# A change to a kernel

A Trainium2 kernel in raw Bass. Each change is traced through the code before it is run; then its result is given, and at the end why.

## The inputs

From the reference program:

~~~python
kernel_name = 'mk_adj_seq_d1_adj_r2_a7f8b7'
~~~

The reference program's inputs, by name, type and shape:

~~~text
x: float32 [8, 1024, 256]
adj: float32 [8, 1024, 1024]
L0_gnn_Wq: float32 [256, 256]
L0_gnn_bq: float32 [256]
L0_gnn_Wk: float32 [256, 256]
L0_gnn_bk: float32 [256]
L0_gnn_Wv: float32 [256, 256]
L0_gnn_bv: float32 [256]
L0_gnn_Wo: float32 [256, 256]
L0_gnn_bo: float32 [256]
L0_gnn_gamma: float32 [256]
L0_gnn_beta: float32 [256]
~~~

## The kernel

This version passes the check below. Parts that the changes do not touch are left out, as marked.

~~~python
from contextlib import ExitStack
import concourse.bass as bass
from concourse import mybir
F32 = mybir.dt.float32
F32R = mybir.dt.float32r
ALU = mybir.AluOpType
ACT = mybir.ActivationFunctionType
P = 128
B, N, D, H = 8, 1024, 256, 8
DK = D // H
DC = D // P
SCALE = float(DK) ** -0.5
LN_EPS = 1e-05
ADJ_MIN = 1e-08
NEVER = 3.0e38
HALVES = 2
TOK = N // HALVES
TT = TOK // P
OUTS = 6
QT = 2
PAIR = QT * P
PAIRS = B * N // PAIR
PPB = N // PAIR
UNITS = H * QT
QUADS = 2
QH = H // QUADS
KT = N // P
HK = KT // 2
AHEAD = 3
EXP_AHEAD = 2
LSLOTS = 4
LOG_STEPS = (11, 14)
GROUPS = P // DK
K_PART = [0, 1, 0, 1]
Q_PART = [0, 0, 1, 1]
HALF = UNITS // QUADS
TURNED_HEADS = (0, 4)
PV_STEPS = {1: (0, 1, 2, 3), 4: (4, 5, 6, 7), 9: (0, 1, 2, 3), 13: (4, 5, 6, 7)}
INV_STEP = 5
OUT_STEP = 10
PROJ_STEPS = (6, 8, 15)
OUTS_PAIR = len(PROJ_STEPS)
SPLIT_STEP = 3
assert OUTS_PAIR * PPB == OUTS * HALVES
STATS_STEPS = (12, 13)
SCALAR_TAKES_A = (3, 6, 7, 9, 14)
def unit(j):
    return 2 * (j // 4) + j % 2, (j % 4) // 2
def turned(j):
    return unit(j)[0] in TURNED_HEADS
RING = 3
def bank_uses(g):
    has_prev, has_cur, projecting = g > 0, g < PAIRS, g < PAIRS - PPB
    order = []
    for j in range(UNITS):
        if has_cur and not turned(j):
            order.append(("a", j))
        if j == INV_STEP and has_prev:
            order.append(("inv", 1))
        if j == HALF + INV_STEP and has_cur:
            order.append(("inv", 0))
        if j - OUT_STEP in range(QT) and has_prev:
            order.append(("out", j - OUT_STEP))
        if j in PROJ_STEPS and projecting:
            order.append(("proj", PROJ_STEPS.index(j)))
        if has_cur and not turned(j):
            order.append(("b", j))
    return order
def evacuator(item):
    return "vector" if item[0] == "a" and item[1] not in SCALAR_TAKES_A else "scalar"
RING_ORDER = [(g, item) for g in range(PAIRS + 1) for item in bank_uses(g)]
PLACE = {entry: n for n, entry in enumerate(RING_ORDER)}
EVACS = {"vector": [0], "scalar": [0]}
for _g, _item in RING_ORDER:
    for _engine, _counts in EVACS.items():
        _counts.append(_counts[-1] + (_item[0] in "ab" and evacuator(_item) == _engine))
def evacuated(g, item, engine):
    return EVACS[engine][PLACE[g, item] + 1]
def bank_of(g, item):
    return PLACE[g, item] % RING
def graph_attention(nc, x, xT, adj, wqT, wkT, wvT, woT, bq, bk, bv, bo, gamma, beta, out):
    x_rows = x.rearrange("b t d -> (b t) d")
    adj_rows = adj.rearrange("b q k -> (b q) k")
    out_rows = out.rearrange("b t d -> (b t) d")
    q_dram = nc.dram_tensor("q_parts", (2 * D, B * N), F32, kind="Internal").ap()
    k_dram = nc.dram_tensor("k_parts", (2 * D, B * N), F32, kind="Internal").ap()
    v_dram = nc.dram_tensor("v_scratch", (B * N, D), F32, kind="Internal").ap()
    q_store = q_dram.rearrange("(l m p) t -> p m l t", l=2, m=DC)
    k_store = k_dram.rearrange("(l m p) t -> p m l t", l=2, m=DC)
    with ExitStack() as ctx:
        def sb(name, shape, dt=F32, scope=ctx):
            return scope.enter_context(nc.sbuf_tensor(name, shape, dt))
        def sem(name):
            return ctx.enter_context(nc.semaphore(name))
# ... lines 95 to 103 left out
        minus_half = sb("minus_half", [P, QT])
        k_stack = sb("k_stack", [P, H, N], F32R)
        q_stack = [sb(f"q_stack{q}", [P, QH, PAIR], F32R) for q in range(QUADS)]
        v_sb = sb("v_sb", [P, QUADS, KT, P])
        w_hi = [sb(f"w_hi{i}", [P, DC, D], F32R) for i in range(3)]
        w_lo = [sb(f"w_lo{i}", [P, DC, D], F32R) for i in range(3)]
        x_raw = sb("x_raw", [P, DC, TOK])
        x_hi = sb("x_hi", [P, DC, TOK], F32R)
        x_lo = sb("x_lo", [P, DC, TOK], F32R)
        turned_probs = sb("turned_probs", [P, GROUPS, KT, QT, DK])
        proj_out = [sb(f"proj_out{s}", [P, 2, TOK], F32R) for s in range(2)]
        adj_in = [sb(f"adj_in{t}", [P, N]) for t in range(QT)]
        log_adj = [sb(f"log_adj{t}", [P, N]) for t in range(QT)]
        neg_logits = [sb(f"neg_logits{s}", [P, N]) for s in range(LSLOTS)]
        neg_max = [sb(f"neg_max{s}", [P, 1]) for s in range(LSLOTS)]
        row_sum = [sb(f"row_sum{q}", [P, QT, QH]) for q in range(QUADS)]
        inv_sum = [sb(f"inv_sum{q}", [P, QT, QH]) for q in range(QUADS)]
        inv_wide = [sb(f"inv_wide{q}", [P, QT, QH, DK]) for q in range(QUADS)]
        inv_bcast = [sb(f"inv_bcast{q}", [P, PAIR]) for q in range(QUADS)]
        attn_T = [sb(f"attn_T{q}", [P, PAIR]) for q in range(QUADS)]
# ... lines 124 to 136 left out
        probs_T = [sb(f"probs_T{q}", [P, QH, KT, PAIR]) for q in range(QUADS)]
        with nc.psum_tensor("proj", [P, OUTS, TOK], F32) as proj:
            pass
        score = [ctx.enter_context(nc.psum_tensor(f"score{s}", [P, N], F32)) for s in range(2)]
        ring = [ctx.enter_context(nc.psum_tensor(f"ring{s}", [P, TOK], F32)) for s in range(RING)]
        attn = ctx.enter_context(nc.psum_tensor("attn", [P, TOK], F32))
# ... lines 143 to 156 left out
        stored = [sem(f"stored{s}") for s in range(2)]
        k_loaded = [sem(f"k_loaded{i}") for i in range(H // 2)]
        q_loaded = [sem(f"q_loaded{q}") for q in range(QUADS)]
        v_loaded = [sem(f"v_loaded{q}") for q in range(QUADS)]
        adj_loaded = [sem(f"adj_loaded{t}") for t in range(QT)]
        x_loaded = sem("x_loaded")
        adj_clipped = sem("adj_clipped")
        log_adj_ready = sem("log_adj_ready")
        scores_ready = sem("scores_ready")
        logits_ready = sem("logits_ready")
        probs_ready = sem("probs_ready")
        half_a_ready = sem("half_a_ready")
        half_b_ready = sem("half_b_ready")
        vector_evac = sem("vector_evac")
        scalar_evac = sem("scalar_evac")
        turned_ready = sem("turned_ready")
        regrouped = sem("regrouped")
        inv_ready = sem("inv_ready")
        inv_widened = sem("inv_widened")
        pv_done = sem("pv_done")
        inv_broadcast = sem("inv_broadcast")
        inv_copied = sem("inv_copied")
        attn_ready = sem("attn_ready")
        out_proj_ready = sem("out_proj_ready")
        x_bo_ready = sem("x_bo_ready")
        resid_ready = sem("resid_ready")
        bn_step = sem("bn_step")
        stats_ready = sem("stats_ready")
        ln_step = sem("ln_step")
        normed_ready = sem("normed_ready")
        out_stored = sem("out_stored")
        def over_pairs(body):
            for g in range(PAIRS):
                b, i = divmod(g, PPB)
                body(g, b, i, g > 0, True, g < PAIRS - 1, b < B - 1)
            body(PAIRS, B, 0, True, False, False, False)
        def regroups(g, head):
            return len(TURNED_HEADS) * g + TURNED_HEADS.index(head) + 1
        def straight_units(g, j):
            return (UNITS - QT * len(TURNED_HEADS)) * g + sum(not turned(x) for x in range(j + 1))
        def turned_units(g, j):
            return QT * len(TURNED_HEADS) * g + sum(turned(x) for x in range(j + 1))
        block = ctx.enter_context(nc.Block())
        @block.sync
        def _(sp):
            def load_weights(i, w):
                sp.dma_start(w_raw[i][:], w.rearrange("(c p) n -> p c n", p=P)).then_inc(weights_in[i], 16)
            def load_x(raw, b, h):
                sp.dma_start(raw[:], xT.rearrange("b (c p) t -> p b c t", p=P)
                             [:, bass.ds(b, 1), :, h * TOK:(h + 1) * TOK].rearrange("p o c t -> p (o c) t")).then_inc(xT_loaded[h], 16)
# ... lines 207 to 216 left out
            sp.dma_start(wo[:], woT.rearrange("(c p) n -> p c n", p=P)).then_inc(consts_in, 16)
            def load_k(i, b):
                for gr in range(GROUPS):
                    row = K_PART[gr] * D + 2 * i * DK
                    sp.dma_start(k_stack[gr * DK:(gr + 1) * DK, 2 * i:2 * i + 2, :].bitcast(F32),
                                 k_dram[row:row + 2 * DK, bass.ds(b * N, N)]
                                 .rearrange("(h d) t -> d h t", h=2)).then_inc(k_loaded[i], 16)
            def load_q(q, g):
                for gr in range(GROUPS):
                    row = Q_PART[gr] * D + q * P
                    sp.dma_start(q_stack[q][gr * DK:(gr + 1) * DK, :, :].bitcast(F32),
                                 q_dram[row:row + P, bass.ds(g * PAIR, PAIR)]
                                 .rearrange("(h d) t -> d h t", h=QH)).then_inc(q_loaded[q], 16)
            def load_v(q, b):
                sp.dma_start(v_sb[:, q], v_dram[bass.ds(b * N, N), q * P:(q + 1) * P]
                             .rearrange("(k p) d -> p k d", p=P)).then_inc(v_loaded[q], 16)
            def load_adj(t, g):
                sp.dma_start(adj_in[t][:], adj_rows[bass.ds(g * PAIR + t * P, P), :]).then_inc(adj_loaded[t], 16)
            def regroup(g, head):
                last = max(j for j in range(UNITS) if unit(j)[0] == head)
                quad = head // QH
                if g > 0:
                    sp.wait_ge(pv_done, QUADS * (g - 1) + quad + 1)
                sp.wait_ge(turned_ready, turned_units(g, last))
                placed = probs_T[quad][:, head % QH].rearrange("p k q -> p (k q)").rearrange(
                    "p (i n) -> p i n", i=GROUPS)
                for i in range(GROUPS):
                    for gr in range(GROUPS):
                        sp.dma_start(placed[gr * DK:(gr + 1) * DK, i, :],
                                     turned_probs[i * DK:(i + 1) * DK, gr].rearrange("p k t r -> p (k t r)")
                                     ).then_inc(regrouped, 16)
            def store_first(dst, src, h, done):
                sp.wait_ge(proj_done, done)
                for m in range(DC):
                    sp.dma_start(dst[:, m, :, h * TOK:(h + 1) * TOK],
                                 src[h][:, m].bitcast(F32)).then_inc(first_stored, 16)
            load_adj(0, 0)
            load_adj(1, 0)
            sp.wait_ge(x_lo_ready, 1)
            load_x(x_raw, 1, 0)
# ... lines 257 to 259 left out
            sp.wait_ge(first_stored, 16 * 6)
            load_k(0, 0)
            load_q(0, 0)
            store_first(q_store, q_out, 1, 8)
            load_k(1, 0)
            load_q(1, 0)
            load_k(2, 0)
            for t in range(QT):
                sp.wait_ge(log_adj_ready, t + 1)
                load_adj(t, 1)
            load_k(3, 0)
            sp.wait_ge(first_stored, 16 * 8)
            def store_projection(g, b, i, n):
                h, o = i // 2, OUTS_PAIR * (i % 2) + n
                sp.wait_ge(proj_done, OUTS * (HALVES * (b + 1) + h) + o + 1)
                token = (b + 1) * N + h * TOK
                if o < 4:
                    dst = (k_store if o < 2 else q_store)[:, o % DC, :, bass.ds(token, TOK)]
                    src = proj_out[o % 2][:].bitcast(F32)
                else:
                    dst = v_dram[bass.ds(token + (o - 4) * 2 * P, 2 * P), :].rearrange("(k p) d -> p k d", p=P)
                    src = proj_out[o % 2][:, 0, :].bitcast(F32).rearrange("p (k d) -> p k d", k=2)
                sp.dma_start(dst, src).then_inc(stored[o % 2], 16)
            def wait_stored(b, counts):
                for buf in range(2):
                    sp.wait_ge(stored[buf], 16 * (HALVES * 3 * b + counts[buf]))
            def attend(g, b, i, has_prev, has_cur, has_next, projecting):
                if not has_cur:
                    store_out(g - 2)
                    store_out(g - 1)
                    return
                last_of_batch = i == PPB - 1
                if projecting and i % 2 == 0 and not (isinstance(g, int) and g == 0):
                    h = i // 2
                    sp.wait_ge(x_lo_ready, HALVES * (b + 1) + h)
                    sp.wait_ge(proj_ready, OUTS * (HALVES * b + h + 1))
                    load_x(x_raw, b + 1, h)
                if i == 0 and has_prev:
                    wait_stored(b, (0, 0))
                    sp.wait_ge(pv_done, QUADS * g - 1)
                    load_v(0, b)
                if last_of_batch and has_next:
                    wait_stored(b, (5, 4))
                    sp.wait_ge(scores_ready, UNITS * g + 4)
                    load_k(0, b + 1)
                regroup(g, 0)
                if has_next:
                    sp.wait_ge(scores_ready, UNITS * g + HALF)
                    load_q(0, g + 1)
                    if last_of_batch:
                        load_k(1, b + 1)
                if not (isinstance(g, int) and g < 2):
                    store_out(g - 2)
                if projecting:
                    store_projection(g, b, i, 0)
                if i == 0 and has_prev:
                    sp.wait_ge(pv_done, QUADS * g)
                    load_v(1, b)
                if last_of_batch and has_next:
                    sp.wait_ge(scores_ready, UNITS * g + 12)
                    load_k(2, b + 1)
                if projecting:
                    store_projection(g, b, i, 1)
                regroup(g, 4)
                if has_prev:
                    sp.wait_ge(resid_ready, QT * g)
                sp.dma_start(x_bo[:], x_rows[bass.ds(g * PAIR, PAIR), :]
                             .rearrange("(s p) d -> p s d", p=P)).then_inc(x_loaded, 16)
                if has_next:
                    sp.wait_ge(scores_ready, UNITS * g + UNITS)
                    load_q(1, g + 1)
                    if last_of_batch:
                        load_k(3, b + 1)
                if projecting or i < PPB - 2:
                    for t in range(QT):
                        sp.wait_ge(log_adj_ready, QT * g + QT + t + 1)
                        load_adj(t, g + 2)
                if projecting:
                    store_projection(g, b, i, 2)
            def store_out(g):
                sp.wait_ge(normed_ready, g + 1)
                sp.dma_start(out_rows[bass.ds(g * PAIR, PAIR), :].rearrange("(s p) d -> p s d", p=P),
                             normed[:]).then_inc(out_stored, 16)
            over_pairs(attend)
            sp.wait_ge(out_stored, 16 * PAIRS)
        @block.tensor
        def _(pe):
            def channel_projection(bank, hi, lo, o):
                w, m = o // 2, o % DC
                terms = [(wp, xp, c) for c in range(DC)
                         for wp, xp in ((w_hi, hi), (w_hi, lo), (w_lo, hi))]
                for s, (wp, xp, c) in enumerate(terms):
                    mm = nc.tensor.matmul(bank, wp[w][:, c, m * P:(m + 1) * P], xp[:, c, :],
                                          start=(s == 0), stop=(s == len(terms) - 1))
                mm.then_inc(proj_ready, 1)
            def value_projection(bank, hi, lo, o):
                for half in range(2):
                    t = 2 * (o - 4) + half
                    terms = [(xp, wp, c) for c in range(DC)
                             for xp, wp in ((hi, w_hi), (lo, w_hi), (hi, w_lo))]
                    for s, (xp, wp, c) in enumerate(terms):
                        mm = nc.tensor.matmul(bank[:, half * D:(half + 1) * D],
                                              xp[:, c, t * P:(t + 1) * P], wp[2][:, c, :],
                                              start=(s == 0), stop=(s == len(terms) - 1))
                mm.then_inc(proj_ready, 1)
            first_x = ((x_hi, x_lo), (x_hi1, x_lo1))
            for h in range(HALVES):
                pe.wait_ge(x_hi_ready, h + 1)
                pe.wait_ge(x_lo_ready, h + 1)
                for o in range(4):
                    if h == 0:
                        pe.wait_ge(w_hi_ready, o // 2 + 1)
                        pe.wait_ge(w_lo_ready, o // 2 + 1)
                    else:
                        pe.wait_ge(proj_done, o + 1)
                    channel_projection(proj[:, o, :], *first_x[h], o)
            pe.wait_ge(w_hi_ready, 3)
            pe.wait_ge(w_lo_ready, 3)
            for h in range(HALVES):
                for o in (4, 5):
                    if h == 1:
                        pe.wait_ge(proj_done, 8 + o - 3)
                    value_projection(proj[:, o, :], *first_x[h], o)
            pe.wait_ge(proj_done, OUTS * HALVES)
            pe.wait_ge(ident_ready, 1)
            pe.wait_ge(consts_in, 16 * 4)
            def scores(g, b, j, first):
                head, t = unit(j)
                quad = j // HALF
                if j % HALF == 0:
                    pe.wait_ge(q_loaded[quad], 16 * GROUPS * (g + 1))
                if j % 4 == 0:
                    pe.wait_ge(k_loaded[j // 4], 16 * GROUPS * (b + 1))
                if not (first and j < 2):
                    pe.wait_ge(logits_ready, UNITS * g + j - 1)
                for n in range(2):
                    mm = nc.tensor.matmul(score[j % 2][:, n * TOK:(n + 1) * TOK],
                                          q_stack[quad][:, head % QH, t * P:(t + 1) * P],
                                          k_stack[:, head, n * TOK:(n + 1) * TOK], start=True, stop=True)
                mm.then_inc(scores_ready, 1)
            def ring_free(g, item):
                k = PLACE[g, item] - RING
                if k < 0:
                    return
                old_g, old = RING_ORDER[k]
                if old[0] == "out":
                    pe.wait_ge(resid_ready, QT * (old_g - 1) + old[1] + 1)
                elif old[0] == "inv":
                    pe.wait_ge(inv_copied, QUADS * (old_g - old[1]) + old[1] + 1)
                elif old[0] == "proj":
                    pe.wait_ge(proj_done, OUTS_PAIR * old_g + OUTS * HALVES + old[1] + 1)
                elif evacuator(old) == "vector":
                    pe.wait_ge(vector_evac, evacuated(old_g, old, "vector"))
                else:
                    pe.wait_ge(scalar_evac, evacuated(old_g, old, "scalar"))
            def transposes(g, j, half):
                bank = ring[bank_of(g, ("ab"[half], j))]
                for k in range(HK):
                    kt = half * HK + k
                    mm = nc.tensor.transpose(bank[:, k * P:(k + 1) * P],
                                             neg_logits[j % LSLOTS][:, kt * P:(kt + 1) * P], ident[:])
                mm.then_inc(half_b_ready if half else half_a_ready, 1)
            def values(g, b, quad, kt):
                if kt in (0, HK):
                    last = ("b" if kt else "a", HALF * quad + HALF - 1)
                    pe.wait_ge(vector_evac, evacuated(g, last, "vector"))
                    pe.wait_ge(scalar_evac, evacuated(g, last, "scalar"))
                if kt == 0:
                    for head in range(quad * QH, quad * QH + QH):
                        if head in TURNED_HEADS:
                            pe.wait_ge(regrouped, 16 * GROUPS * GROUPS * regroups(g, head))
                    if not isinstance(b, int) or b > 0:
                        pe.wait_ge(v_loaded[quad], 16 * b)
                    if not (isinstance(g, int) and g == 0 and quad == 0):
                        pe.wait_ge(attn_ready, QUADS * g + quad)
                for hh in range(QH):
                    if quad * QH + hh in TURNED_HEADS:
                        probs = probs_T[quad][:, hh].rearrange("p k q -> p (k q)").rearrange(
                            "p (i k t r) -> p k t i r", i=GROUPS, k=KT, t=QT)[:, kt]
                    else:
                        probs = probs_T[quad][:, hh, kt, :]
                    mm = nc.tensor.matmul(attn[hh * DK:(hh + 1) * DK, 0:PAIR],
                                          v_sb[:, quad, kt, hh * DK:(hh + 1) * DK],
                                          probs, start=(kt == 0), stop=(kt == KT - 1))
                if kt == KT - 1:
                    mm.then_inc(pv_done, 1)
            def broadcast_inverse(g, quad):
                pe.wait_ge(inv_widened, QUADS * g + quad + 1)
                for t in range(QT):
                    mm = nc.tensor.transpose(ring[bank_of(g + quad, ("inv", quad))][:, t * P:(t + 1) * P],
                                             inv_wide[quad][:, t, :, :].rearrange("p h d -> p (h d)"), ident[:])
                mm.then_inc(inv_broadcast, 1)
            def output_projection(g, t):
                if t == 0:
                    pe.wait_ge(attn_ready, QUADS * g + QUADS)
                for quad in range(QUADS):
                    mm = nc.tensor.matmul(ring[bank_of(g + 1, ("out", t))][:, 0:D], attn_T[quad][:, t * P:(t + 1) * P],
                                          wo[:, quad, :], start=(quad == 0), stop=(quad == QUADS - 1))
                mm.then_inc(out_proj_ready, 1)
            for j in range(AHEAD):
                scores(0, 0, j, True)
            def attend(g, b, i, has_prev, has_cur, has_next, projecting):
                first = not has_prev
                for j in range(UNITS):
# ... lines 464 to 468 left out
                    if has_cur and not turned(j):
                        pe.wait_ge(probs_ready, UNITS * g + j + 1)
                        ring_free(g, ("a", j))
                        transposes(g, j, 0)
# ... lines 473 to 486 left out
                    if j in PROJ_STEPS and projecting:
                        n = PROJ_STEPS.index(j)
                        h, o = i // 2, OUTS_PAIR * (i % 2) + n
                        if o == 0:
                            pe.wait_ge(x_hi_ready, HALVES * (b + 1) + h + 1)
                            pe.wait_ge(x_lo_ready, HALVES * (b + 1) + h + 1)
                        ring_free(g, ("proj", n))
                        (channel_projection if o < 4 else value_projection)(
# ... lines 495 to 500 left out
        def _(act):
            nc.scalar.preload_act_table_set("natural_log_exp_and_others")
            def split_weights(i):
                act.wait_ge(weights_in[i], 16)
                nc.scalar.activation(w_hi[i][:], w_raw[i][:], ACT.Copy,
                                     scale=SCALE if i == 1 else 1.0).then_inc(w_hi_ready, 1)
            def split_x(raw, b, h):
                act.wait_ge(xT_loaded[h], 16 * (b + 1))
                if b > 0:
                    act.wait_ge(proj_ready, OUTS * (HALVES * b + h))
                nc.scalar.activation((x_hi1 if raw is x_raw1 else x_hi)[:], raw[:], ACT.Copy).then_inc(x_hi_ready, 1)
            split_weights(0)
            split_x(x_raw, 0, 0)
            split_weights(1)
            split_weights(2)
            act.wait_ge(biases_in, 16 * 3)
            act.wait_ge(bias_scaled, 1)
            split_x(x_raw1, 0, 1)
            def high_part(dst, bank, ready, o):
                act.wait_ge(proj_ready, ready)
                nc.scalar.activation(dst, bank, ACT.Identity,
                                     bias=(bk_col if o < 2 else bqs_col)[:, o % DC:o % DC + 1]).then_inc(proj_hi_done, 1)
            for h in range(HALVES):
                for o in range(4):
                    high_part((k_out if o < 2 else q_out)[h][:, o % DC, 0, :], proj[:, o, :], 4 * h + o + 1, o)
            def log_adjacency(g, t):
                act.wait_ge(adj_clipped, QT * g + t + 1)
                nc.scalar.activation(log_adj[t][:], adj_in[t][:], ACT.Ln).then_inc(log_adj_ready, 1)
            def exponential(g, j):
                head, t = unit(j)
                act.wait_ge(logits_ready, UNITS * g + j + 1)
                nc.scalar.activation(neg_logits[j % LSLOTS][:], neg_logits[j % LSLOTS][:], ACT.Exp,
                                     bias=neg_max[j % LSLOTS][:], scale=-1.0,
                                     accum_out=row_sum[j // HALF][:, t, head % QH:head % QH + 1]
                                     ).then_inc(probs_ready, 1)
            for j in range(EXP_AHEAD):
                log_adjacency(0, j)
                exponential(0, j)
            def copy_inverse(g, quad):
                act.wait_ge(inv_broadcast, QUADS * g + quad + 1)
                nc.scalar.copy(inv_bcast[quad][:], ring[bank_of(g + quad, ("inv", quad))][:, 0:PAIR]).then_inc(inv_copied, 1)
            def attend(g, b, i, has_prev, has_cur, has_next, projecting):
                for j in range(UNITS):
                    if has_next and j in LOG_STEPS:
                        t = LOG_STEPS.index(j)
                        act.wait_ge(logits_ready, UNITS * g + 14 + 2 * t)
                        log_adjacency(g + 1, t)
                    if has_cur:
                        if j + EXP_AHEAD < UNITS:
                            exponential(g, j + EXP_AHEAD)
                        elif has_next:
                            exponential(g + 1, j + EXP_AHEAD - UNITS)
                        head, t = unit(j)
                        if j == 0 and not has_prev:
                            act.wait_ge(first_stored, 16 * 8)
                        if j % HALF == 0 and has_prev:
                            act.wait_ge(pv_done, QUADS * g + j // HALF - 1)
                    if projecting and i % 2 == 0 and j == SPLIT_STEP:
                        split_x(x_raw, b + 1, i // 2)
                    for half in range(2):
# ... lines 561 to 564 left out
                        if half == 1 and j in PROJ_STEPS and projecting:
                            n = PROJ_STEPS.index(j)
                            h, o = i // 2, OUTS_PAIR * (i % 2) + n
                            if o < 4:
                                if not (isinstance(b, int) and b == 0 and i == 0 and o < 2):
                                    act.wait_ge(stored[o % 2], 16 * (3 * (HALVES * b + h) + o // 2))
                                high_part(proj_out[o % 2][:, 0, :], ring[bank_of(g, ("proj", n))][:, :],
                                          OUTS * (HALVES * (b + 1) + h) + o + 1, o)
                        use = ("ab"[half], j)
                        if has_cur and not turned(j) and evacuator(use) == "scalar":
                            act.wait_ge(half_b_ready if half else half_a_ready, straight_units(g, j))
                            nc.scalar.copy(probs_T[j // HALF][:, head % QH, half * HK:(half + 1) * HK, t * P:(t + 1) * P],
                                           ring[bank_of(g, use)][:, :].rearrange("p (k q) -> p k q", k=HK)
# ... lines 578 to 580 left out
        def _(dve):
            def split_weights(i):
                dve.wait_ge(w_hi_ready, i + 1)
                nc.vector.scalar_tensor_tensor(w_lo[i][:], w_raw[i][:], SCALE if i == 1 else 1.0,
                                               w_hi[i][:].bitcast(F32), ALU.mult, ALU.subtract).then_inc(w_lo_ready, 1)
            def split_x(raw, b, h):
                n = HALVES * b + h
                dve.wait_ge(x_hi_ready, n + 1)
                hi, lo = (x_hi1, x_lo1) if raw is x_raw1 else (x_hi, x_lo)
                nc.vector.tensor_tensor(lo[:], raw[:], hi[:].bitcast(F32), ALU.subtract).then_inc(x_lo_ready, 1)
            split_weights(0)
            split_x(x_raw, 0, 0)
            split_weights(1)
            split_weights(2)
            dve.wait_ge(biases_in, 16 * 3)
            nc.vector.tensor_scalar(bqs_col[:], bq_col[:], SCALE, None, ALU.mult).then_inc(bias_scaled, 1)
            dve.wait_ge(bias_scaled, 1)
            split_x(x_raw1, 0, 1)
            def low_part(dst, hi, bank, n, o):
                dve.wait_ge(proj_hi_done, 4 * n + o + 1)
                nc.vector.scalar_tensor_tensor(dst, bank, (bk_col if o < 2 else bqs_col)[:, o % DC:o % DC + 1],
                                               hi.bitcast(F32), ALU.add, ALU.subtract).then_inc(proj_done, 1)
            def values_out(dst, bank, ready):
                dve.wait_ge(proj_ready, ready)
                nc.vector.tensor_tensor(dst, bank.rearrange("p (s q d) -> p s q d", s=2, q=QUADS),
                                        bv_row[:].rearrange("p (q d) -> p q d", q=QUADS).unsqueeze(1)
                                        .broadcast_to([P, 2, QUADS, P]), ALU.add).then_inc(proj_done, 1)
            for h in range(HALVES):
                for o in range(4):
                    dst = (k_out if o < 2 else q_out)[h]
                    low_part(dst[:, o % DC, 1, :], dst[:, o % DC, 0, :], proj[:, o, :], h, o)
            for h in range(HALVES):
                for o in (4, 5):
                    kt = TT * h + 2 * (o - 4)
                    values_out(v_sb[:, :, kt:kt + 2, :].rearrange("p q s d -> p s q d"), proj[:, o, :], 8 + 2 * h + o - 3)
            def logits(g, j):
                head, t = unit(j)
                if j in (0, 2):
                    dve.wait_ge(log_adj_ready, QT * g + t + 1)
                dve.wait_ge(scores_ready, UNITS * g + j + 1)
                back_g, back_j = (g, j - LSLOTS) if j >= LSLOTS else (g - 1, j - LSLOTS + UNITS)
                if back_g >= 0 and turned(back_j):
                    dve.wait_ge(turned_ready, turned_units(back_g, back_j))
                nc.vector.tensor_tensor_reduce(neg_logits[j % LSLOTS][:], score[j % 2][:], log_adj[t][:], -1.0,
                                               NEVER, ALU.add, ALU.min,
                                               neg_max[j % LSLOTS][:]).then_inc(logits_ready, 1)
            for j in range(AHEAD):
                logits(0, j)
            def turn(g, j):
                head, t = unit(j)
                dve.wait_ge(probs_ready, UNITS * g + j + 1)
                if t == 0 and regroups(g, head) > 1:
                    dve.wait_ge(regrouped, 16 * GROUPS * GROUPS * (regroups(g, head) - 1))
                nc.vector.transpose(turned_probs[:, :, :, t, :].rearrange("p g k r -> p k g r"),
                                    neg_logits[j % LSLOTS][:].rearrange("p (k g r) -> p k g r", k=KT, g=GROUPS)
                                    ).then_inc(turned_ready, 1)
            def inverse(g, quad):
                dve.wait_ge(probs_ready, UNITS * g + 8 * quad + 8)
                nc.vector.reciprocal(inv_sum[quad][:], row_sum[quad][:]).then_inc(inv_ready, 1)
            def normalise(g, quad):
                dve.wait_ge(pv_done, QUADS * g + quad + 1)
                dve.wait_ge(inv_copied, QUADS * g + quad + 1)
                nc.vector.tensor_tensor(attn_T[quad][:], attn[:, 0:PAIR], inv_bcast[quad][:],
                                        ALU.mult).then_inc(attn_ready, 1)
            def residual(g, t, first):
                dve.wait_ge(out_proj_ready, QT * g + t + 1)
                if t == 0:
                    dve.wait_ge(x_bo_ready, g + 1)
                    if not first:
                        dve.wait_ge(normed_ready, g)
                nc.vector.tensor_tensor(resid[:, t, :], ring[bank_of(g + 1, ("out", t))][:, 0:D], x_bo[:, t, :],
                                        ALU.add).then_inc(resid_ready, 1)
            def statistics(g, t):
                dve.wait_ge(resid_ready, QT * g + t + 1)
                nc.vector.bn_stats(stats[:, t, :], resid[:, t, :]).then_inc(bn_step, 1)
            def mean_variance(g):
                dve.wait_ge(bn_step, QT * g + QT)
                for t in range(QT):
                    nc.vector.bn_aggr(mean_var[:, t, :], stats[:, t, :]).then_inc(stats_ready, 1)
            def attend(g, b, i, has_prev, has_cur, has_next, projecting):
                for j in range(UNITS):
                    if j % HALF == 0 and has_prev:
                        normalise(g - 1, j // HALF)
                    if has_cur:
                        head, t = unit(j)
                        for half in range(2):
                            use = ("ab"[half], j)
                            if j == 0 and not has_prev and half == 0:
                                dve.wait_ge(first_stored, 16 * 8)
                            if j % HALF == 0 and has_prev and half == 0:
                                dve.wait_ge(pv_done, QUADS * g + j // HALF - 1)
                            if not turned(j) and evacuator(use) == "vector":
                                dve.wait_ge(half_b_ready if half else half_a_ready, straight_units(g, j))
                                nc.vector.tensor_copy(probs_T[j // HALF][:, head % QH, half * HK:(half + 1) * HK, t * P:(t + 1) * P],
                                                      ring[bank_of(g, use)][:, :].rearrange("p (k q) -> p k q", k=HK)
# ... lines 676 to 685 left out
                    if j in PROJ_STEPS and projecting:
# ... lines 687 to 691 left out
                        else:
                            dve.wait_ge(stored[o % 2], 16 * (3 * (HALVES * b + h) + o // 2))
                            values_out(buf[:, 0, :].bitcast(F32).rearrange("p (s q d) -> p s q d", s=2, q=QUADS),
                                       bank, OUTS * (HALVES * (b + 1) + h) + o + 1)
# ... lines 696 to 705 left out
        def _(pool):
# ... lines 707 to 713 left out
            def clip(g):
                for t in range(QT):
                    pool.wait_ge(adj_loaded[t], 16 * (g + 1))
                    nc.gpsimd.tensor_scalar(adj_in[t][:], adj_in[t][:], ADJ_MIN, None, ALU.max).then_inc(adj_clipped, 1)
            clip(0)
            def layer_norm(g, first):
# ... lines 720 to 738 left out
            def widen(g, quad):
                pool.wait_ge(inv_ready, QUADS * g + quad + 1)
                nc.gpsimd.tensor_copy(inv_wide[quad][:], inv_sum[quad][:].unsqueeze(3)
                                      .broadcast_to([P, QT, QH, DK])).then_inc(inv_widened, 1)
            def attend(g, b, i, has_prev, has_cur, has_next, projecting):
                if has_next:
                    clip(g + 1)
                if has_cur:
                    widen(g, 0)
                if has_cur:
                    pool.wait_ge(x_loaded, 16 * (g + 1))
                    nc.gpsimd.tensor_tensor(x_bo[:], x_bo[:], bo_row[:].unsqueeze(1).broadcast_to([P, QT, D]),
                                            ALU.add).then_inc(x_bo_ready, 1)
                    widen(g, 1)
                if has_prev:
                    layer_norm(g - 1, isinstance(g, int) and g == 1)
            over_pairs(attend)
def kernel(x, adj, L0_gnn_Wq, L0_gnn_bq, L0_gnn_Wk, L0_gnn_bk, L0_gnn_Wv, L0_gnn_bv, L0_gnn_Wo, L0_gnn_bo,
# ... lines 757 to 769 left out
    args = {name: nc.dram_tensor(name, a.shape, mybir.dt.from_np(a.dtype), kind="ExternalInput").ap()
            for name, a in arrays.items()}
    out = nc.dram_tensor("out", x.shape, F32, kind="ExternalOutput").ap()
# ... lines 773 to 776 left out
~~~

## The check

Each version is built for the chip and then run in the instruction-level simulator with its race detector on. The run must end, and the outputs must be finite and agree with the reference within bounds. A version can fail by a data race, a semaphore race, a deadlock, NaN or inf, wrong values, a read of memory that it has not written, or a refusal by the build. The simulator fills memory that was never written with NaN and refuses most reads of bytes that still belong to an earlier tile.

## Change 1, to the kernel above

~~~diff
--- before.py
+++ after.py
@@ -29,12 +29,13 @@
 AHEAD = 3
 EXP_AHEAD = 2
 LSLOTS = 4
-LOG_STEPS = (11, 14)
+LOG_STEPS = (10, 14)
 GROUPS = P // DK
 K_PART = [0, 1, 0, 1]
 Q_PART = [0, 0, 1, 1]
 HALF = UNITS // QUADS
 TURNED_HEADS = (0, 4)
+TURNED_SLOTS = 3
 PV_STEPS = {1: (0, 1, 2, 3), 4: (4, 5, 6, 7), 9: (0, 1, 2, 3), 13: (4, 5, 6, 7)}
 INV_STEP = 5
 OUT_STEP = 10
@@ -43,9 +44,9 @@
 SPLIT_STEP = 3
 assert OUTS_PAIR * PPB == OUTS * HALVES
 STATS_STEPS = (12, 13)
-SCALAR_TAKES_A = (3, 6, 7, 9, 14)
+VECTOR_TAKES_A = (4, 6, 12, 14)
 def unit(j):
-    return 2 * (j // 4) + j % 2, (j % 4) // 2
+    return QH * (j // HALF) + j % QH, j % HALF // QH
 def turned(j):
     return unit(j)[0] in TURNED_HEADS
 RING = 3
@@ -67,7 +68,7 @@
             order.append(("b", j))
     return order
 def evacuator(item):
-    return "vector" if item[0] == "a" and item[1] not in SCALAR_TAKES_A else "scalar"
+    return "vector" if item[0] == "a" and item[1] in VECTOR_TAKES_A else "scalar"
 RING_ORDER = [(g, item) for g in range(PAIRS + 1) for item in bank_uses(g)]
 PLACE = {entry: n for n, entry in enumerate(RING_ORDER)}
 EVACS = {"vector": [0], "scalar": [0]}
@@ -110,7 +111,7 @@
         x_raw = sb("x_raw", [P, DC, TOK])
         x_hi = sb("x_hi", [P, DC, TOK], F32R)
         x_lo = sb("x_lo", [P, DC, TOK], F32R)
-        turned_probs = sb("turned_probs", [P, GROUPS, KT, QT, DK])
+        turned_probs = [sb(f"turned_probs{s}", [P, GROUPS, KT, DK]) for s in range(TURNED_SLOTS)]
         proj_out = [sb(f"proj_out{s}", [P, 2, TOK], F32R) for s in range(2)]
         adj_in = [sb(f"adj_in{t}", [P, N]) for t in range(QT)]
         log_adj = [sb(f"log_adj{t}", [P, N]) for t in range(QT)]
@@ -170,7 +171,7 @@
         vector_evac = sem("vector_evac")
         scalar_evac = sem("scalar_evac")
         turned_ready = sem("turned_ready")
-        regrouped = sem("regrouped")
+        regrouped = [sem(f"regrouped{s}") for s in range(TURNED_SLOTS)]
         inv_ready = sem("inv_ready")
         inv_widened = sem("inv_widened")
         pv_done = sem("pv_done")
@@ -190,8 +191,8 @@
                 b, i = divmod(g, PPB)
                 body(g, b, i, g > 0, True, g < PAIRS - 1, b < B - 1)
             body(PAIRS, B, 0, True, False, False, False)
-        def regroups(g, head):
-            return len(TURNED_HEADS) * g + TURNED_HEADS.index(head) + 1
+        def in_place(n):
+            return 16 * GROUPS * GROUPS * ((n - 1) // TURNED_SLOTS + 1)
         def straight_units(g, j):
             return (UNITS - QT * len(TURNED_HEADS)) * g + sum(not turned(x) for x in range(j + 1))
         def turned_units(g, j):
@@ -232,19 +233,21 @@
                              .rearrange("(k p) d -> p k d", p=P)).then_inc(v_loaded[q], 16)
             def load_adj(t, g):
                 sp.dma_start(adj_in[t][:], adj_rows[bass.ds(g * PAIR + t * P, P), :]).then_inc(adj_loaded[t], 16)
-            def regroup(g, head):
-                last = max(j for j in range(UNITS) if unit(j)[0] == head)
-                quad = head // QH
+            def regroup(g, j):
+                if not turned(j):
+                    return
+                head, t = unit(j)
+                n = turned_units(g, j)
                 if g > 0:
-                    sp.wait_ge(pv_done, QUADS * (g - 1) + quad + 1)
-                sp.wait_ge(turned_ready, turned_units(g, last))
-                placed = probs_T[quad][:, head % QH].rearrange("p k q -> p (k q)").rearrange(
-                    "p (i n) -> p i n", i=GROUPS)
+                    sp.wait_ge(pv_done, QUADS * (g - 1) + j // HALF + 1)
+                sp.wait_ge(turned_ready, n)
+                placed = probs_T[j // HALF][:, head % QH].rearrange("p k q -> p (k q)").rearrange(
+                    "p (i t n) -> p i t n", i=GROUPS, t=QT)
                 for i in range(GROUPS):
                     for gr in range(GROUPS):
-                        sp.dma_start(placed[gr * DK:(gr + 1) * DK, i, :],
-                                     turned_probs[i * DK:(i + 1) * DK, gr].rearrange("p k t r -> p (k t r)")
-                                     ).then_inc(regrouped, 16)
+                        sp.dma_start(placed[gr * DK:(gr + 1) * DK, i, t, :],
+                                     turned_probs[(n - 1) % TURNED_SLOTS][i * DK:(i + 1) * DK, gr]
+                                     .rearrange("p k r -> p (k r)")).then_inc(regrouped[(n - 1) % TURNED_SLOTS], 16)
             def store_first(dst, src, h, done):
                 sp.wait_ge(proj_done, done)
                 for m in range(DC):
@@ -298,42 +301,51 @@
                     wait_stored(b, (0, 0))
                     sp.wait_ge(pv_done, QUADS * g - 1)
                     load_v(0, b)
+                regroup(g, 0)
+                regroup(g, 2)
                 if last_of_batch and has_next:
                     wait_stored(b, (5, 4))
-                    sp.wait_ge(scores_ready, UNITS * g + 4)
+                    sp.wait_ge(scores_ready, UNITS * g + 6)
                     load_k(0, b + 1)
-                regroup(g, 0)
+                regroup(g, 4)
                 if has_next:
                     sp.wait_ge(scores_ready, UNITS * g + HALF)
                     load_q(0, g + 1)
                     if last_of_batch:
                         load_k(1, b + 1)
-                if not (isinstance(g, int) and g < 2):
+                if g >= 2:
                     store_out(g - 2)
+                regroup(g, 6)
                 if projecting:
                     store_projection(g, b, i, 0)
                 if i == 0 and has_prev:
                     sp.wait_ge(pv_done, QUADS * g)
                     load_v(1, b)
-                if last_of_batch and has_next:
-                    sp.wait_ge(scores_ready, UNITS * g + 12)
-                    load_k(2, b + 1)
+                regroup(g, 8)
                 if projecting:
                     store_projection(g, b, i, 1)
-                regroup(g, 4)
+                regroup(g, 10)
                 if has_prev:
                     sp.wait_ge(resid_ready, QT * g)
                 sp.dma_start(x_bo[:], x_rows[bass.ds(g * PAIR, PAIR), :]
                              .rearrange("(s p) d -> p s d", p=P)).then_inc(x_loaded, 16)
+                if last_of_batch and has_next:
+                    sp.wait_ge(scores_ready, UNITS * g + 14)
+                    load_k(2, b + 1)
+                regroup(g, 12)
                 if has_next:
                     sp.wait_ge(scores_ready, UNITS * g + UNITS)
                     load_q(1, g + 1)
                     if last_of_batch:
                         load_k(3, b + 1)
-                if projecting or i < PPB - 2:
-                    for t in range(QT):
-                        sp.wait_ge(log_adj_ready, QT * g + QT + t + 1)
-                        load_adj(t, g + 2)
+                more_adj = projecting or i < PPB - 2
+                if more_adj:
+                    sp.wait_ge(log_adj_ready, QT * g + QT + 1)
+                    load_adj(0, g + 2)
+                regroup(g, 14)
+                if more_adj:
+                    sp.wait_ge(log_adj_ready, QT * g + QT + 2)
+                    load_adj(1, g + 2)
                 if projecting:
                     store_projection(g, b, i, 2)
             def store_out(g):
@@ -388,8 +400,8 @@
                 quad = j // HALF
                 if j % HALF == 0:
                     pe.wait_ge(q_loaded[quad], 16 * GROUPS * (g + 1))
-                if j % 4 == 0:
-                    pe.wait_ge(k_loaded[j // 4], 16 * GROUPS * (b + 1))
+                if j % HALF in (0, 2):
+                    pe.wait_ge(k_loaded[head // 2], 16 * GROUPS * (b + 1))
                 if not (first and j < 2):
                     pe.wait_ge(logits_ready, UNITS * g + j - 1)
                 for n in range(2):
@@ -425,9 +437,10 @@
                     pe.wait_ge(vector_evac, evacuated(g, last, "vector"))
                     pe.wait_ge(scalar_evac, evacuated(g, last, "scalar"))
                 if kt == 0:
-                    for head in range(quad * QH, quad * QH + QH):
-                        if head in TURNED_HEADS:
-                            pe.wait_ge(regrouped, 16 * GROUPS * GROUPS * regroups(g, head))
+                    for j in range(HALF * quad, HALF * quad + HALF):
+                        if turned(j):
+                            n = turned_units(g, j)
+                            pe.wait_ge(regrouped[(n - 1) % TURNED_SLOTS], in_place(n))
                     if not isinstance(b, int) or b > 0:
                         pe.wait_ge(v_loaded[quad], 16 * b)
                     if not (isinstance(g, int) and g == 0 and quad == 0):
@@ -435,7 +448,7 @@
                 for hh in range(QH):
                     if quad * QH + hh in TURNED_HEADS:
                         probs = probs_T[quad][:, hh].rearrange("p k q -> p (k q)").rearrange(
-                            "p (i k t r) -> p k t i r", i=GROUPS, k=KT, t=QT)[:, kt]
+                            "p (i t k r) -> p k t i r", i=GROUPS, t=QT, k=KT)[:, kt]
                     else:
                         probs = probs_T[quad][:, hh, kt, :]
                     mm = nc.tensor.matmul(attn[hh * DK:(hh + 1) * DK, 0:PAIR],
@@ -543,7 +556,7 @@
                 for j in range(UNITS):
                     if has_next and j in LOG_STEPS:
                         t = LOG_STEPS.index(j)
-                        act.wait_ge(logits_ready, UNITS * g + 14 + 2 * t)
+                        act.wait_ge(logits_ready, UNITS * g + 12 + 4 * t)
                         log_adjacency(g + 1, t)
                     if has_cur:
                         if j + EXP_AHEAD < UNITS:
@@ -615,7 +628,7 @@
                     values_out(v_sb[:, :, kt:kt + 2, :].rearrange("p q s d -> p s q d"), proj[:, o, :], 8 + 2 * h + o - 3)
             def logits(g, j):
                 head, t = unit(j)
-                if j in (0, 2):
+                if j in (0, QH):
                     dve.wait_ge(log_adj_ready, QT * g + t + 1)
                 dve.wait_ge(scores_ready, UNITS * g + j + 1)
                 back_g, back_j = (g, j - LSLOTS) if j >= LSLOTS else (g - 1, j - LSLOTS + UNITS)
@@ -627,11 +640,11 @@
             for j in range(AHEAD):
                 logits(0, j)
             def turn(g, j):
-                head, t = unit(j)
+                n = turned_units(g, j)
                 dve.wait_ge(probs_ready, UNITS * g + j + 1)
-                if t == 0 and regroups(g, head) > 1:
-                    dve.wait_ge(regrouped, 16 * GROUPS * GROUPS * (regroups(g, head) - 1))
-                nc.vector.transpose(turned_probs[:, :, :, t, :].rearrange("p g k r -> p k g r"),
+                if n > TURNED_SLOTS:
+                    dve.wait_ge(regrouped[(n - 1) % TURNED_SLOTS], in_place(n - TURNED_SLOTS))
+                nc.vector.transpose(turned_probs[(n - 1) % TURNED_SLOTS][:].rearrange("p g k r -> p k g r"),
                                     neg_logits[j % LSLOTS][:].rearrange("p (k g r) -> p k g r", k=KT, g=GROUPS)
                                     ).then_inc(turned_ready, 1)
             def inverse(g, quad):
~~~

### Trace

1. The diff in order.
   - `LOG_STEPS` (11,14) to (10,14).
   - `TURNED_SLOTS = 3`; `VECTOR_TAKES_A` replaces `SCALAR_TAKES_A`; `unit` is remapped; `evacuator` follows.
   - `turned_probs` and `regrouped` become three-entry lists; `regroups` gives way to `in_place`.
   - `regroup` works per unit, with a new layout (i t n) in `probs_T`.
   - SP `attend`: eight regroup calls, moved K loads with thresholds 6 and 14, split adjacency loads.
   - PE: `k_loaded` waits at j%8 in (0,2), `regrouped` waits per unit, a new moving view.
   - ACT: threshold `12 + 4 * t`. DVE: `log_adj_ready` wait at j in (0,4); `turn` uses slots.

2. Unit map. j=0..3 are heads 0..3 with t=0, j=4..7 the same heads with t=1, j=8..11 heads 4..7 with t=0, j=12..15 with t=1. All 16 (head, t) pairs appear once, and quad is still j//8. Turned units are 0, 4, 8, 12, so calls to `regroup` at 2, 6, 10, 14 return at once. `straight_units` is 12g plus a count, `turned_units` is 4g+1..4g+4.

3. Ring. `bank_uses` skips 0, 4, 8, 12; PE, ACT and DVE test the same `turned(j)` and the same `evacuator`. Of (4,6,12,14), only a6 and a14 reach the vector engine. Does `values` index a missing entry? It looks up ("a",7), ("b",7), ("a",15), ("b",15), all straight. Around step 6 the order is a5, inv, b5, a6, proj, b6, a7: a7 needs a6 gone, which DVE evacuates at step 6 with no need of a7. Around 10 the order is a10, out0, b10, a11, out1, b11, a13, inv0, b13: out1 waits on residual 0, inv0 on residual 1. Each wait points backwards. PSUM stays at 4+3+1 = 8 banks, and reuse waits on the evacuating engine, so two engines do not meet on a bank.

4. Adjacency. May ACT overwrite `log_adj[0]` at step 10? Its readers in pair g are logits 0..3 and 8..11; the wait is 16g+12, which needs logits 11. For t=1 the wait is 16g+16, covering 12..15. With `AHEAD` of 3 the thresholds fall at about DVE steps 8 and 12, ahead of ACT's 10 and 14. New values are first used by logits(g+1,0), waiting 2(g+1)+1, and logits(g+1,4), waiting 2(g+1)+2. In the prelude logits 0..2 all use t=0, and `log_adjacency(0,0)` comes first. SP reloads `adj_in[0]` after 2g+3 and `adj_in[1]` after 2g+4, the counts of the matching Ln reads.

5. K loads. Heads 0,1 are last read at j=4,5: threshold 6 fits. Heads 2,3 end at j=7: `HALF` fits. Heads 4,5 end at 13: threshold 14 fits. Heads 6,7: 16. PE waits before j=0, 2, 8, 10 on `k_loaded[0..3]`, before each first reader. Could scores(0,0,2) in the prelude hang for `k_loaded[1]`? SP issues `load_k(1,0)` after `proj_done` 8, before SP waits on `log_adj_ready`; PE has passed all twelve projections by then. No cycle. `k_loaded[3]` is first needed at j=10.

6. Turned slots. n=1,2,3 take slots 0,1,2; n=4 (g=0, j=12) takes slot 0 and waits `regrouped[0] >= in_place(1)` = 256, the full 16 DMAs of 16. n=5 waits slot 1 at 256; n=7 waits slot 0 at `in_place(4)` = 512; n=128, the last, is slot 1 and waits `in_place(125)` = 256·42 = 10752, since (124)//3+1 = 42. Can increments of two fills mix below a threshold? A refill's DMAs follow `turned_ready` n, which follows the completed n-3 fill, so no. The Trainium skill (DMA: Bandwidth & Descriptors) says only the full count means all data has landed; every wait here is on whole fills. PE waits for every turned unit of the quad: 4g+1, 4g+2 for quad 0 and 4g+3, 4g+4 for quad 1.

7. Layout. The 32x32 transpose puts key r of block (k,g), query group i, at partition 32i+r, free (g,k,query). `placed` splits 2048 into i=4, t=2, n=256. The DMA takes partitions 32i.. of group gr, (k r) = 256 elements, to partitions 32gr.., slot (i,t). PE reads "(i t k r) -> p k t i r" at kt: query = 128t+32i+r, with key 32gr+r. That equals the straight heads' order. Partitions come from dim 0 only on both sides, and the last dim is contiguous.

8. Overwrites. `regroup` in pair g waits `pv_done` 2(g-1)+1 or +2, the last read of that quad. At g=0 SP has waited `first_stored` 128 and then `turned_ready`. DMA writes head slot 0, while ACT and DVE copies write slots 1..3. `neg_logits` reuse: logits(g,4) has back unit 0, turned, and waits its `turned_ready`; logits(g,0) has back unit (g-1,12), count 4g. For straight units, `scores_ready` of j follows the transposes of j-4 if the scores run three ahead; the skill's TensorE page has matmuls complete in program order.

9. SP queue as a deadlock source. Order in pair g: regroup 0, regroup 4, `load_q(0)`, `store_out(g-2)`, store n=0 (step 6), regroup 8, store n=1 (step 8), x_bo after `resid_ready` 2g (step 11), regroup 12, `load_q(1)`, adjacency 0 (10), adjacency 1 (14), store n=2 (15). Does any wait need something later on SP? Residual of g-1 needs `x_bo_ready` g and `normed_ready` g-1, fed by pair g-1's loads and stores. turn(g,12) needs regroup(g,0), turn(g,8) needs regroup(g-1,12): both earlier. values(g,quad 0) at step 9 needs regroup 0 and 4. scores(g+1,0) needs `load_q(0)`, and adjacency for g+1 came in pair g-1. Everything points back. In a last pair, `wait_stored(b, (5, 4))` counts stores issued by i=2: 3+2 and 3+1.

10. Space. `turned_probs` goes from 8192 to 3·4096 = 12288 bytes. The large printed tensors come to 32768 + 8192 + 8192 + 12288 + 12288 + 12288 + 8192 + 8192 + 8192 + 16384 + 6144 + 65536 = 198656 bytes, against about 212992 usable. The omitted constants, x_bo, resid and normed may take some 13000, leaving little, but the total cannot be formed from printed lines.

11. Omitted lines hold the calls to `turn`, `logits` and `scores` in the loops and the increment after the copies; the untouched ones are not guessed at. `regroups` has no remaining printed use.

12. Weighing: no fault was found in values, ordering or waits. The riskiest new access is turn(g,12) rewriting slot (n-1)%3 while SP DMAs may still read it; `dve.wait_ge(regrouped[(n - 1) % TURNED_SLOTS], in_place(n - TURNED_SLOTS))` closes it. The remaining doubt is the 4 KiB growth. The forecast is a pass.

Verdict before the run: it passes the check (chance of passing: 88 in 100).

### Result

The version passed the check. It also gave the right result on a Trainium2 chip.

## Why change 1 passed

A near version failed with a semaphore race:

~~~text
SemaphoreRace: SP (I-152) increments semaphore 140:regrouped from 512 to 528 and is not ordered after PE (I-3609)'s wait for it >= 512, which can be met by SP (I-111) (incremented it to 16), SP (I-112) (incremented it to 32), SP (I-113) (incremented it to 48), SP (I-114) (incremented it to 64), SP (I-115) (incremented it to 80), SP (I-116) (incremented it to 96), SP (I-117) (incremented it to 112), SP (I-118) (incremented it to 128), SP (I-119) (incremented it to 144), SP (I-120) (incremented it to 160), SP (I-121) (incremented it to 176), SP (I-122) (incremented it to 192), SP (I-123) (incremented it to 208), SP (I-124) (incremented it to 224), SP (I-125) (incremented it to 240), SP (I-126) [cut]
~~~

From that version to this one:

~~~diff
--- before.py
+++ after.py
@@ -172,5 +172,5 @@
         scalar_evac = sem("scalar_evac")
         turned_ready = sem("turned_ready")
-        regrouped = sem("regrouped")
+        regrouped = [sem(f"regrouped{s}") for s in range(TURNED_SLOTS)]
         inv_ready = sem("inv_ready")
         inv_widened = sem("inv_widened")
@@ -192,4 +192,6 @@
                 body(g, b, i, g > 0, True, g < PAIRS - 1, b < B - 1)
             body(PAIRS, B, 0, True, False, False, False)
+        def in_place(n):
+            return 16 * GROUPS * GROUPS * ((n - 1) // TURNED_SLOTS + 1)
         def straight_units(g, j):
             return (UNITS - QT * len(TURNED_HEADS)) * g + sum(not turned(x) for x in range(j + 1))
@@ -246,5 +248,5 @@
                         sp.dma_start(placed[gr * DK:(gr + 1) * DK, i, t, :],
                                      turned_probs[(n - 1) % TURNED_SLOTS][i * DK:(i + 1) * DK, gr]
-                                     .rearrange("p k r -> p (k r)")).then_inc(regrouped, 16)
+                                     .rearrange("p k r -> p (k r)")).then_inc(regrouped[(n - 1) % TURNED_SLOTS], 16)
             def store_first(dst, src, h, done):
                 sp.wait_ge(proj_done, done)
@@ -436,5 +438,8 @@
                     pe.wait_ge(scalar_evac, evacuated(g, last, "scalar"))
                 if kt == 0:
-                    pe.wait_ge(regrouped, 16 * GROUPS * GROUPS * turned_units(g, HALF * quad + HALF - 1))
+                    for j in range(HALF * quad, HALF * quad + HALF):
+                        if turned(j):
+                            n = turned_units(g, j)
+                            pe.wait_ge(regrouped[(n - 1) % TURNED_SLOTS], in_place(n))
                     if not isinstance(b, int) or b > 0:
                         pe.wait_ge(v_loaded[quad], 16 * b)
@@ -639,5 +644,5 @@
                 dve.wait_ge(probs_ready, UNITS * g + j + 1)
                 if n > TURNED_SLOTS:
-                    dve.wait_ge(regrouped, 16 * GROUPS * GROUPS * (n - TURNED_SLOTS))
+                    dve.wait_ge(regrouped[(n - 1) % TURNED_SLOTS], in_place(n - TURNED_SLOTS))
                 nc.vector.transpose(turned_probs[(n - 1) % TURNED_SLOTS][:].rearrange("p g k r -> p k g r"),
                                     neg_logits[j % LSLOTS][:].rearrange("p (k g r) -> p k g r", k=KT, g=GROUPS)
~~~

The place that could break most easily is the count that says a turned unit is in place. Each fill is `GROUPS * GROUPS` = 16 DMAs of 16, so 256.

In the near version all fills raised one `regrouped`, and PE's first wait was 256 · `turned_units(0, 7)` = 512, the first two fills. In `regroup`, fill 3 (j=8) waits only for `turned_ready` 3, since at g=0 there is no `pv_done` wait; none of SP's printed waits before it is on `regrouped`, and `turn` skips its wait because 3 is not above `TURNED_SLOTS`. Its DMAs may be in flight with fills 1 and 2. I-152 takes the count from 512 to 528, so it is the 33rd DMA, fill 3's first. By the near version's formula, PE waits for exactly 512 only in `values` at g=0, quad 0, so that is PE (I-3609)'s wait.

The deciding rule is the message's, and the Trainium skill (DMA: Bandwidth & Descriptors) gives the reason: a later DMA's early completions can fill an earlier one's count, hence one semaphore per in-flight slot.

Here fills 1, 2, 3 raise separate semaphores. Fill 4 returns to slot 0 only after `dve.wait_ge(regrouped[(n - 1) % TURNED_SLOTS], in_place(n - TURNED_SLOTS))` has seen 256. So no later fill can help meet a threshold.

The original kernel also had one `regrouped`, but a single buffer: `turn` waited at t == 0 for all earlier regroups, so fills never overlapped.

The trace in hindsight. The forecast was right. Step 6 decided it: it asked whether increments of two fills can mix below a threshold, and closed that with the wait on the fill three before. Recounted, 256, 512 and 256 · 42 = 10752 hold, as does the 198656-byte sum of step 10. Step 12 names the slot rewrite as the main risk; the same wait also protects the semaphore. Step 8 rests on the left-out lines ("if the scores run three ahead"), as does the timing in step 4, and step 10 guesses the unprinted tensors at "some 13000". The result settles the space doubt, since the build accepted the kernel.

To carry over. When one staging buffer becomes several slots whose DMA fills may overlap, check that no wait on a shared completion count can be met by a later fill's increments. A semaphore per slot, with each refill issued after a wait for that slot's full previous count, closes it.
